# A change to a kernel

A Trainium2 kernel in Tile for eight cores. Each change is traced through the code before it is run; then its result is given, and at the end why.

## The reference

~~~python
import numpy as np
import jax
import jax.numpy as jnp
def _softmax(x, axis=-1):
    return jax.nn.softmax(x, axis=axis)
def _gelu(x):
    return jax.nn.gelu(x, approximate=True)
def _silu(x):
    return jax.nn.silu(x)
def _sigmoid(x):
    return jax.nn.sigmoid(x)
def _layernorm(x, axis=-1, eps=1e-05):
    m = jnp.mean(x, axis=axis, keepdims=True)
    v = jnp.var(x, axis=axis, keepdims=True)
    return (x - m) / jnp.sqrt(v + eps)
def _scatter_add(tgt, idx, src, axis=0):
    return tgt.at[idx].add(src)
def _segment_sum(src, seg, n):
    return jax.ops.segment_sum(src, seg, n)
kernel_name = 'mk_xattn_ffn_d1_seqx_r4_265f0b'
def setup_float32(seed: int=0):
    np.random.seed(seed)
    _w = jnp.asarray
    def _rec_inputs():
        import jax
        import jax.numpy as jnp
        _rk = jax.random.key(0)
        x = 7.22e-05 + 1 * jax.random.normal(jax.random.fold_in(_rk, 1), (8, 112, 512), jnp.float32)
        _lenS = 112 - jax.random.randint(jax.random.fold_in(_rk, 7), (8,), 0, max(1, 112 // 4) + 1, jnp.int32)
        _lenS2 = 375 - jax.random.randint(jax.random.fold_in(_rk, 8), (8,), 0, max(1, 375 // 4) + 1, jnp.int32)
        _ctx_512P = jax.random.normal(jax.random.fold_in(_rk, 11), (8, 16, 128), jnp.float32)
        _ctx_512c = jax.random.dirichlet(jax.random.fold_in(_rk, 511), 0.3 * jnp.ones((16,), jnp.float32), (8, 375))
        _ctx_512t = jnp.einsum('bsk,bkd->bsd', _ctx_512c, _ctx_512P)
        _ctx_512t = _ctx_512t * jax.lax.rsqrt(jnp.mean(jnp.square(_ctx_512t)) + 1e-12) * 0.953939
        ctx_512 = -0.000514642 + 1.00011 * (_ctx_512t + 0.3 * jax.random.normal(jax.random.fold_in(_rk, 611), (8, 375, 128), jnp.float32))
        return (x, ctx_512)
    x, ctx_512 = _rec_inputs()
    def _L0_xattn_setup():
        import jax, jax.numpy as jnp
        import numpy as np
        B, S, H, NH, L = (2, 512, 512, 16, 128)
        HD = H // NH
        key = jax.random.key(0)
        k1, k2, k3, k4, k5 = jax.random.split(key, 5)
        scale = 0.02
        return {'q': jax.random.normal(k1, (B, S, H), dtype=jnp.float32), 'latent_kv': jax.random.normal(k2, (B, S, L), dtype=jnp.float32), 'Wq': jax.random.normal(k3, (H, H), dtype=jnp.float32) * scale, 'Wkv_expand': jax.random.normal(k4, (2 * H, L), dtype=jnp.float32) * scale, 'Wout': jax.random.normal(k5, (H, H), dtype=jnp.float32) * scale}
    _L0_xattn_all = _L0_xattn_setup()
    _L0_xattn_in = {k: v for k, v in _L0_xattn_all.items() if k in ('Wq', 'Wkv_expand', 'Wout')}
    del _L0_xattn_all
    def _L0_ffn_setup():
        import jax, jax.numpy as jnp
        import numpy as np
        TOP_K = 2
        key = jax.random.key(0)
        ks = jax.random.split(key, 6)
        B, S, H, F, E = (1, 512, 512, 352, 8)
        Fs = 2 * F
        std = jnp.float32(0.02)
        return {'hidden_states': jax.random.normal(ks[0], (B, S, H), jnp.float32), 'gate_weight': jax.random.normal(ks[1], (E, H), jnp.float32) * std, 'gate_up_weights': jax.random.normal(ks[2], (E, 2 * F, H), jnp.float32) * std, 'down_weights': jax.random.normal(ks[3], (E, H, F), jnp.float32) * std, 'shared_gate_up': jax.random.normal(ks[4], (2 * Fs, H), jnp.float32) * std, 'shared_down': jax.random.normal(ks[5], (H, Fs), jnp.float32) * std}
    _L0_ffn_all = _L0_ffn_setup()
    _L0_ffn_in = {k: v for k, v in _L0_ffn_all.items() if k in ('gate_weight', 'gate_up_weights', 'down_weights', 'shared_gate_up', 'shared_down')}
    del _L0_ffn_all
    return {'x': x, 'ctx_512': ctx_512, 'L0_xattn_Wq': _L0_xattn_in['Wq'], 'L0_xattn_Wkv_expand': _L0_xattn_in['Wkv_expand'], 'L0_xattn_Wout': _L0_xattn_in['Wout'], 'L0_ffn_gate_weight': _L0_ffn_in['gate_weight'], 'L0_ffn_gate_up_weights': _L0_ffn_in['gate_up_weights'], 'L0_ffn_down_weights': _L0_ffn_in['down_weights'], 'L0_ffn_shared_gate_up': _L0_ffn_in['shared_gate_up'], 'L0_ffn_shared_down': _L0_ffn_in['shared_down']}
def reference_float32(x, ctx_512, L0_xattn_Wq, L0_xattn_Wkv_expand, L0_xattn_Wout, L0_ffn_gate_weight, L0_ffn_gate_up_weights, L0_ffn_down_weights, L0_ffn_shared_gate_up, L0_ffn_shared_down):
    import jax
    import jax.numpy as jnp
    def _L0_xattn_ref(q, latent_kv, Wq, Wkv_expand, Wout):
        import jax, jax.numpy as jnp
        import numpy as np
        B, S, H, NH, L = (2, 512, 512, 16, 128)
        HD = H // NH
        b, sq, _ = q.shape
        sk = latent_kv.shape[1]
        qp = q @ Wq.T
        kv = latent_kv @ Wkv_expand.T
        k, v = jnp.split(kv, 2, axis=-1)
        qh = qp.reshape(b, sq, NH, HD).transpose(0, 2, 1, 3)
        kh = k.reshape(b, sk, NH, HD).transpose(0, 2, 1, 3)
        vh = v.reshape(b, sk, NH, HD).transpose(0, 2, 1, 3)
        inv_sqrt_d = 1.0 / jnp.sqrt(jnp.float32(HD))
        scores = jnp.einsum('bhqd,bhkd->bhqk', qh, kh) * inv_sqrt_d
        causal = jnp.tril(jnp.ones((sq, sk), dtype=bool))
        scores = jnp.where(causal, scores, jnp.finfo(scores.dtype).min)
        attn = jax.nn.softmax(scores, axis=-1)
        out = jnp.einsum('bhqk,bhkd->bhqd', attn, vh)
        out = out.transpose(0, 2, 1, 3).reshape(b, sq, H)
        return out @ Wout.T
    def _L0_ffn_ref(hidden_states, gate_weight, gate_up_weights, down_weights, shared_gate_up, shared_down):
        import jax, jax.numpy as jnp
        import numpy as np
        TOP_K = 2
        B, S, H = hidden_states.shape
        E, twoF, _ = gate_up_weights.shape
        F = twoF // 2
        T = B * S
        x = hidden_states.reshape(T, H)
        logits = x @ gate_weight.T
        scores = jax.nn.softmax(logits, axis=-1)
        topk_w, topk_idx = jax.lax.top_k(scores, TOP_K)
        combine = jnp.zeros((T, E), x.dtype).at[jnp.arange(T)[:, None], topk_idx].add(topk_w)
        gu = jnp.einsum('th,efh->tef', x, gate_up_weights)
        act = jax.nn.silu(gu[..., :F]) * gu[..., F:]
        y = jnp.einsum('tef,te,ehf->th', act, combine, down_weights)
        Fs = shared_gate_up.shape[0] // 2
        sgu = x @ shared_gate_up.T
        sact = jax.nn.silu(sgu[:, :Fs]) * sgu[:, Fs:]
        y = y + sact @ shared_down.T
        return y.reshape(B, S, H)
    x = x + _L0_xattn_ref(_layernorm(x, axis=-1), ctx_512, L0_xattn_Wq, L0_xattn_Wkv_expand, L0_xattn_Wout)
    x = x + _L0_ffn_ref(_layernorm(x, axis=-1), L0_ffn_gate_weight, L0_ffn_gate_up_weights, L0_ffn_down_weights, L0_ffn_shared_gate_up, L0_ffn_shared_down)
    return x
_drawn_inputs = setup_float32
def setup_float32(seed=0):
    import zlib
    import numpy as np
    out = dict(_drawn_inputs(seed))
    spreads = {}
    factors = {'L0_xattn_Wq': 8.0,
     'L0_ffn_gate_weight': 5.505,
     'L0_ffn_gate_up_weights': 4.622,
     'L0_ffn_down_weights': 4.645,
     'L0_ffn_shared_gate_up': 3.661,
     'L0_ffn_shared_down': 3.662}
    for name, (base, spread) in spreads.items():
        noise = np.random.default_rng([zlib.crc32(name.encode()), seed]).standard_normal(out[name].shape)
        drawn = base * np.exp(spread * noise) if base else spread * noise
        out[name] = jnp.asarray(drawn.astype(out[name].dtype))
    for name, factor in factors.items():
        out[name] = (out[name] * factor).astype(out[name].dtype)
    return out
def setup_inputs():
    return {k: jnp.asarray(v).astype(jnp.bfloat16) for k, v in setup_float32(0).items()}
def reference(**inputs):
    out = reference_float32(**{k: v.astype(jnp.float32) for k, v in inputs.items()})
    return jax.tree.map(lambda v: v.astype(jnp.bfloat16), out)
~~~

## The kernel

This version passes the check below. Lines that stand in the diff are not repeated here, as marked.

~~~python
from concourse import mybir, bass
BF = mybir.dt.bfloat16
F32 = mybir.dt.float32
I32 = mybir.dt.int32
ACTF = mybir.ActivationFunctionType
ALU = mybir.AluOpType
AX = mybir.AxisListType
ET = mybir.EngineType
T = 112
H = 512
NH = 16
# ... lines 12 to 22 stand in the diff
NEG = -1e30
SCALE = 1.0 / (32.0 ** 0.5)
EPS = 1e-5
GROUPS = [list(range(8))]
ALL = ("core_a", "core_b", "hbm")
def input_shard_spec():
    return {
        "x": (ALL, None, None),
        "ctx_512": (ALL, None, None),
        "L0_ffn_gate_up_weights": (ALL, None, None),
        "L0_ffn_down_weights": (ALL, None, None),
        "L0_ffn_shared_gate_up": (ALL, None),
        "L0_ffn_shared_down": (None, ALL),
    }
def kernel(tc, ins, outs):
    nc = tc.nc
    out = outs[0]
    with tc.sbuf_pool(name="sb", bufs=1) as sb, tc.psum_pool(name="ps", bufs=1) as ps:
        _body(tc, nc, ins, out, sb, ps)
# ... lines 42 to 48 stand in the diff
        else:
            S.copy(o, i)
# ... lines 51 to 57 stand in the diff
    xn2 = sb.tile([T, H], BF, name="xn2")
# ... lines 59 to 70 stand in the diff
                        posm[:].unsqueeze(2).to_broadcast([T, E, CAP]), ALU.is_equal)
        return pm
    def fill(pm, snd):
        for k in range(4):
            d = bank(name="d")
            PE.matmul(d[:, 0:E * CAP], lhsT=xn2[:, k * 128:(k + 1) * 128], rhs=flat(pm[:]), start=True, stop=True)
            cast("sv"[k % 2], snd[:, :, k * CAP:(k + 1) * CAP],
                 d[:, 0:E * CAP].rearrange("p (a b) -> p a b", a=E))
    def pw_of(pm):
        pw = sb.tile([T, NT, E, SL], BF, name="pw", tag="pw", bufs=1)
        V.tensor_tensor(pw[:].rearrange("p t e a -> p e t a"), pm[:].rearrange("p e (t a) -> p e t a", t=NT),
                        comb[:].unsqueeze(2).unsqueeze(3).to_broadcast([T, E, NT, SL]), ALU.mult)
        return pw
# ... lines 84 to 124 stand in the diff
                                             repeat="R p f -> S p R f")
        cc.wait_inc(sem, inc, acquire=[gat[:, hf]])
    def store(hf):
        nc.sync.dma_start(out=out[:, :, hf * 256:(hf + 1) * 256].rearrange("b t h -> t b h"), in_=gat[:, hf])
    with tc.manual_schedule(engines={ET.PE, ET.Activation, ET.DVE, ET.SP}):
        x = sb.tile([T, H], BF, name="x")
        nc.sync.dma_start(out=x[:], in_=ins["x"][0])
        wq = sb.tile([128, 4, H], BF, name="wq")
        nc.sync.dma_start(out=wq[:], in_=ins["L0_xattn_Wq"].rearrange("(a p) l -> p a l", p=128))
        ctx = sb.tile([T, L], BF, name="ctx")
        nc.sync.dma_start(out=ctx[:], in_=ins["ctx_512"][0, 0:T, :])
        wkv = sb.tile([128, 4, 2, L], BF, name="wkv")
        nc.sync.dma_start(out=wkv[:], in_=ins["L0_xattn_Wkv_expand"].rearrange("(a p b) l -> p a b l", p=128, b=2))
        sgu = sb.tile([88, 2, H], BF, name="sgu")
        nc.sync.dma_start(out=sgu[:], in_=ins["L0_ffn_shared_gate_up"].rearrange("(a p) l -> p a l", p=88))
        sdn = sb.tile([128, 4, 88], BF, name="sdn")
        nc.sync.dma_start(out=sdn[:], in_=ins["L0_ffn_shared_down"].rearrange("(p a) l -> p a l", a=4))
        gw = sb.tile([E, H], BF, name="gw")
        nc.sync.dma_start(out=gw[:], in_=ins["L0_ffn_gate_weight"][:, :])
        wo = sb.tile([128, 4, H], BF, name="wo")
        nc.sync.dma_start(out=wo[:], in_=ins["L0_xattn_Wout"].rearrange("(a p) l -> p a l", p=128))
        wgu = sb.tile([128, 2, 3, H], BF, name="wgu")
        gu_in = ins["L0_ffn_gate_up_weights"][0].rearrange("(g f) h -> g f h", g=2)
        for g in range(2):
            nc.sync.dma_start(out=wgu[:, g, 0:2, :], in_=gu_in[g, 0:256, :].rearrange("(t p) h -> p t h", p=128))
        nc.sync.dma_start(out=wgu[0:96, :, 2, :], in_=gu_in[:, 256:352, :].rearrange("g p h -> p g h"))
        wdn = sb.tile([128, 4, F], BF, name="wdn")
        nc.sync.dma_start(out=wdn[:], in_=ins["L0_ffn_down_weights"][0].rearrange("(a p) l -> p a l", p=128))
        S.preload_act_table_set("natural_log_exp_and_others")
        G.memset(ident[:], 1.0)
        G.affine_select(out=ident[:], in_=ident[:], pattern=[[-1, 128]], compare_op=ALU.is_equal,
                        fill=0.0, base=0, channel_multiplier=1)
        epst = sb.tile([128, 1], F32, name="epst")
        G.memset(epst[:], EPS)
        mS = sb.tile([T, T], BF, name="mS")
        G.memset(mS[:], 0.0)
        G.affine_select(out=mS[:], in_=mS[:], pattern=[[-1, T]], compare_op=ALU.is_ge,
                        fill=NEG, base=0, channel_multiplier=1)
        vv = sb.tile([T, NH, 33], BF, name="vv")
        G.memset(vv[:, :, 32:33], 1.0)
        mT = sb.tile([T, T], BF, name="mT")
        G.memset(mT[:], 0.0)
        G.affine_select(out=mT[:], in_=mT[:], pattern=[[1, T]], compare_op=ALU.is_ge,
                        fill=NEG, base=0, channel_multiplier=-1)
        shw = sb.tile([128, 1216], BF, name="shw")
        G.memset(shw[:, 704:1216], 0.0)
        ones = sb.tile([T, 128], BF, name="ones")
        G.memset(ones[:], 1.0)
        up = sb.tile([T, T], BF, name="up")
# ... lines 174 to 189 stand in the diff
        mv1 = sb.tile([T, 2], F32, name="mv1")
        V.bn_aggr(mv1[:], st1[:])
        ln1 = sb.tile([T, 1], F32, name="ln1")
        S.activation(ln1[:], mv1[:, 1:2], ACTF.Ln, bias=epst[0:T, :])
        rs1 = sb.tile([T, 1], F32, name="rs1")
        S.activation(rs1[:], ln1[:], ACTF.Exp, scale=-0.5)
        xn = sb.tile([T, H], BF, name="xn")
        V.tensor_scalar(xn[:], x[:], mv1[:, 0:1], rs1[:], ALU.subtract, ALU.mult)
        tx = bank(BF, "tx")
        for k in range(4):
            PE.transpose(tx[:, k * T:(k + 1) * T], x[:, k * 128:(k + 1) * 128], ident[0:T, 0:T])
        xT = sb.tile([128, 4, T], BF, name="xT")
# ... lines 202 to 243 stand in the diff
                PE.matmul(qps[:, c * T:(c + 1) * T], lhsT=wqT[:, k, c].rearrange("p j d -> p (j d)"), rhs=xnT[:, k, :],
                          start=(k == 0 and c == 0), stop=(k == 3), skip_group_check=True)
        kps = bank(name="kps")
        for c in range(4):
            PE.matmul(kps[:, c * T:(c + 1) * T],
                      lhsT=wkT[:, c].rearrange("l j d b -> l (j d b)"),
                      rhs=ctxT[:], start=True, stop=True)
        qT = sb.tile([128, 4, T], BF, name="qT")
# ... lines 252 to 270 stand in the diff
        G.tensor_copy(ghl[:, 0, :], gcf[:])
        G.tensor_tensor(ghl[:, 1, :], gcf[:], ghl[:, 0, :], ALU.subtract)
        with tc.collective(replica_groups=GROUPS, shared_outs=[shT[:], rcv[:], yr[:], gat[:]], sems=6) as cc:
            inc = cc.remote_dma_broadcast_einops(shT[:], shw[:], remote_sem=cc.sems[0], repeat="R p f -> S p R f")
            cc.wait_inc(cc.sems[0], inc, acquire=[shT[:]])
            mSb = mS[:].unsqueeze(1).to_broadcast([T, 4, T])
            mTb = mT[:].unsqueeze(1).to_broadcast([T, 4, T])
            nm = sb.tile([T, 4, 4], BF, name="nm")
            sms, sts = {}, {}
            def smask(j, d, m, name):
                s = bank(name=name)
                d[j] = s[0:T, 0:4 * T].rearrange("p (a b) -> p a b", a=4)
                PE.matmul(d[j], lhsT=ident[0:T, 0:T], rhs=m, start=True, stop=False)
            def smax(j):
                for c in range(4):
                    PE.matmul(sms[j][:, c, :], lhsT=qT[32 * j:32 * j + 32, c, :], rhs=kT[32 * j:32 * j + 32, c, :],
                              start=False, stop=(c == 3))
                V.tensor_reduce(nm[:, j, :], sms[j], axis=AX.X, op=ALU.max, negate=True)
            def strans(j):
                for c in range(4):
                    PE.matmul(sts[j][:, c, :], lhsT=kT[32 * j:32 * j + 32, c, :], rhs=qT[32 * j:32 * j + 32, c, :],
                              start=False, stop=False)
            pT = sb.tile([T, 4, 4, T], BF, name="pT")
            def sexp(j):
                sv = sts[j]
                for c in range(4):
                    PE.matmul(sv[:, c, :], lhsT=nm[:, j, c:c + 1].to_broadcast([T, T]), rhs=ident[0:T, 0:T],
# ... lines 298 to 310 stand in the diff
            def ot(j, eng):
                tob = bank(BF, "tob")
                PE.transpose(tob[:, 0:T], on[:, j].rearrange("q c d -> q (c d)"), ident[0:T, 0:T])
                cast(eng, oT[:, j, :], tob[:, 0:T])
            def wotm(p):
                tw = bank(BF, "two")
                for jj in range(2):
                    for a in range(4):
                        j = 2 * p + jj
                        PE.transpose(tw[:, jj * 512 + a * 128: jj * 512 + (a + 1) * 128],
                                     wo[:, a, j * 128:(j + 1) * 128], ident[:])
                return tw
            def woe(eng, j, tw):
                cast(eng, woT[:, j, :], tw[:, (j % 2) * 512:(j % 2) * 512 + 512])
            ovs = {}
            def avm(j):
                ovs[j] = bank(name="ob")[0:T, 0:132].rearrange("q (c d) -> q c d", c=4)
                for c in range(4):
                    PE.matmul(ovs[j][:, c, :], lhsT=pT[:, j, c, :], rhs=vv[:, 4 * j + c, :], start=True, stop=True)
            def avn(j):
                ov = ovs[j]
                V.reciprocal(rd_[:, j, :], ov[:, :, 32])
                V.tensor_tensor(on[:, j], ov[:, :, 0:32], rd_[:, j, :].unsqueeze(2).to_broadcast([T, 4, 32]), ALU.mult)
            for j in range(3):
                smask(j, sms, mSb, "s")
            smax(0)
            smax(1)
# ... lines 338 to 363 stand in the diff
                    PE.transpose(tg[:, k * 16 + i * 8: k * 16 + i * 8 + 8], ghl[:, i, k * 128:(k + 1) * 128],
# ... lines 365 to 379 stand in the diff
                    PE.matmul(gwo_ps[:, m * 16:m * 16 + 16], lhsT=wo[:, a, m * 128:(m + 1) * 128],
                              rhs=gT[:, a].rearrange("p i e -> p (i e)"), start=(a == 0), stop=(a == 3))
# ... lines 382 to 416 stand in the diff
            S.activation(ln2[:], mv2[:, 1:2], ACTF.Ln, bias=epst[0:T, :])
            rs2 = sb.tile([T, 1], F32, name="rs2")
# ... lines 419 to 433 stand in the diff
            fill(pm, snd)
            inc = cc.remote_dma_broadcast_einops(rcv[:], snd[:], remote_sem=cc.sems[1], rearrange="R p S f -> S p R f")
            cc.wait_inc(cc.sems[1], inc, acquire=[rcv[:]])
            nb = sb.tile([T, 1], F32, name="nb")
            V.tensor_scalar(nb[:], m8[:, 0:1], rs2[:], -1.0, ALU.mult, ALU.mult)
            ex = sb.tile([T, E], F32, name="ex")
            sm = sb.tile([T, 1], F32, name="sm")
            S.activation(ex[:], lg[:], ACTF.Exp, bias=nb[:], scale=rs2[:], accum_out=sm[:])
            S.preload_act_table_set("silu_and_others")
            t2 = bank(BF, "t2")
            for k in range(4):
# ... lines 445 to 452 stand in the diff
            pw = pw_of(pm)
            tds = []
            for t in range(3):
                tw = bank(BF, "twd")
                for a in range(4):
                    PE.transpose(tw[0:FT[t], a * 128:(a + 1) * 128], wdn[:, a, FO[t]:FO[t] + FT[t]], ident[:])
                cast("vsv"[t], wdT[0:FT[t], t, :], tw[0:FT[t], 0:512])
            sact = sb.tile([88, 8, T], BF, name="sact")
            for i2 in range(2):
                gb = bank(name="sg")
                ub = bank(name="su")
                for i in range(4):
                    ii = 4 * i2 + i
                    for b, s0 in ((gb, 0), (ub, 4)):
                        for k in range(4):
                            o = k * 176 + 88 * (ii % 2)
                            PE.matmul(b[0:88, i * T:(i + 1) * T], lhsT=shT[:, s0 + ii // 2, o:o + 88], rhs=xn2T[:, k, :],
                                      start=(k == 0), stop=(k == 3))
                sg = sb.tile([88, 4 * T], F32, name="ssg", bufs=2)
                S.activation(sg[:], gb[0:88, 0:4 * T], ACTF.Silu)
# ... lines 473 to 528 stand in the diff
~~~

## The check

Each version is built for the chip and then run in the instruction-level simulator with its race detector on. The run must end, and the outputs must be finite and agree with the reference within bounds. A version can fail by a data race, a semaphore race, a deadlock, NaN or inf, wrong values, a read of memory that it has not written, or a refusal by the build. The simulator fills memory that was never written with NaN and refuses most reads of bytes that still belong to an earlier tile. Tile gives a tile its slot at its first write; tiles of one tag take their slots in the order in which the code first writes them, while other ready work may be reordered; a deadlock over slots is found when the kernel is built. The race detector takes semaphore waits and drains, with what follows from them, as order. Queue order serves between TensorE's matmuls and transposes, except in the row-tile case below; on another engine it does not order a compute instruction's write after an earlier compute instruction's read, whatever the distance. It also counts as data races, when nothing orders them, two engines on one PSUM bank and 32-partition quadrant, reads included; two matmuls from different row tiles of one tiling mode into one bank and quadrant; and two Pool instructions in which different Q7 cores both read or both write the same 16 partitions, the cores being counted from each operand's start partition. A wait on an engine's compute instruction covers its earlier compute instructions. Most reads of SBUF or PSUM bytes last written under another tensor's name are refused, padding included.

## Change 1, to the kernel above

~~~diff
--- before.py
+++ after.py
@@ -12,11 +12,12 @@
 L = 128
 F = 352
 E = 8
-SL = 14
-NT = 4
+SL = 16
+NT = 3
 CAP = SL * NT
-HS = CAP // 2
-NS = E * HS
+ROUNDS = 3
+OFF = 256.0
+PARTS = ((0, 2), (2, 3))
 PAY = 4 * CAP + 2
 FT = (128, 128, 96)
 FO = (0, 128, 256)
@@ -42,7 +43,7 @@
 def _body(tc, nc, ins, out, sb, ps):
     V, S, G, PE = nc.vector, nc.scalar, nc.gpsimd, nc.tensor
     def bank(dt=F32, name="bk"):
-        return ps.tile([128, 512 if dt == F32 else 1024], dt, name=name, tag="bank", bufs=7)
+        return ps.tile([128, 512 if dt == F32 else 1024], dt, name=name, tag="bank", bufs=8)
     def cast(eng, o, i):
         if eng == "v":
             V.tensor_copy(o, i)
@@ -51,7 +52,7 @@
     def flat(ap):
         return ap.rearrange("p a b -> p (a b)")
     rcv = sb.tile([128, E, PAY], BF, name="rcv")
-    yr = sb.tile([T, NT, H], BF, name="yr")
+    yr = sb.tile([128, NT, H], BF, name="yr")
     shT = sb.tile([128, 8, 1216], BF, name="shT")
     res = sb.tile([T, H], BF, name="res")
     gat = sb.tile([T, 2, 8, H // 2], BF, name="gat")
@@ -59,12 +60,11 @@
     mask = sb.tile([T, E], BF, name="mask")
     posm = sb.tile([T, E], BF, name="posm")
     comb = sb.tile([T, E], BF, name="comb")
-    x1 = ps.tile([128, 512], F32, name="x1")
     fli = sb.tile([1, 1], I32, name="fli")
     wguT = sb.tile([128, 4, 2, F], BF, name="wguT")
     wdT = sb.tile([128, 3, H], BF, name="wdT")
     ident = sb.tile([128, 128], BF, name="ident")
-    iot = sb.tile([T, 2, CAP], BF, name="iot")
+    iot = sb.tile([T, ROUNDS, CAP], BF, name="iot")
     def slots(rd):
         pm = sb.tile([T, E, CAP], BF, name="pm", tag="pm", bufs=1)
         V.tensor_tensor(pm[:], iot[:, rd, :].unsqueeze(1).to_broadcast([T, E, CAP]),
@@ -84,41 +84,40 @@
     def pw_transposed(pw):
         tp = bank(BF, "tp")
         for t in range(NT):
-            PE.transpose(tp[0:T, t * T:(t + 1) * T], pw[:, t, :, :].rearrange("p e a -> p (e a)"), ident[0:T, 0:T])
-        pwT = sb.tile([T, NT, T], BF, name="pwT", tag="pwT", bufs=1)
-        cast("s", flat(pwT[:]), tp[0:T, 0:NT * T])
+            PE.transpose(tp[:, t * T:(t + 1) * T], pw[:, t, :, :].rearrange("p e a -> p (e a)"), ident[0:T, 0:T])
+        pwT = sb.tile([128, NT, T], BF, name="pwT", tag="pwT", bufs=1)
+        cast("s", flat(pwT[:]), tp[:, 0:NT * T])
         return pwT
     def expert(hf, f):
+        lo, hi = PARTS[hf]
+        ns = E * (hi - lo) * SL
         rv = rcv[:, :, 0:4 * CAP].rearrange("p r (k s) -> p r k s", k=4)
         gu = bank(name="gu")
         for g in range(2):
             for k in range(4):
-                PE.matmul(gu[0:FT[f], g * NS:(g + 1) * NS].rearrange("p (a b) -> p a b", a=E),
+                PE.matmul(gu[0:FT[f], g * ns:(g + 1) * ns].rearrange("p (a b) -> p a b", a=E),
                           lhsT=wguT[:, k, g, FO[f]:FO[f] + FT[f]],
-                          rhs=rv[:, :, k, hf * HS:(hf + 1) * HS], start=(k == 0), stop=(k == 3))
-        sg = sb.tile([128, NS], F32, name="esg", tag="esg", bufs=3)
-        S.activation(sg[0:FT[f], :], gu[0:FT[f], 0:NS], ACTF.Silu)
+                          rhs=rv[:, :, k, lo * SL:hi * SL], start=(k == 0), stop=(k == 3))
+        sg = sb.tile([128, 2 * E * SL], F32, name="esg", tag="esg", bufs=3)
+        S.activation(sg[0:FT[f], 0:ns], gu[0:FT[f], 0:ns], ACTF.Silu)
         ac = sb.tile([128, 2, E, SL], BF, name="eac", tag="eac", bufs=6)
-        V.tensor_tensor(ac[0:FT[f]].rearrange("p t r a -> p r t a"),
-                        sg[0:FT[f], :].rearrange("p (r t a) -> p r t a", r=E, t=2),
-                        gu[0:FT[f], NS:2 * NS].rearrange("p (r t a) -> p r t a", r=E, t=2), ALU.mult)
+        V.tensor_tensor(ac[0:FT[f], 0:hi - lo].rearrange("p t r a -> p r t a"),
+                        sg[0:FT[f], 0:ns].rearrange("p (r t a) -> p r t a", r=E, a=SL),
+                        gu[0:FT[f], ns:2 * ns].rearrange("p (r t a) -> p r t a", r=E, a=SL), ALU.mult)
         return ac
     def down(t, acts, ysb):
         y = bank(name="y")
         for f in range(3):
-            PE.matmul(y[0:T, :], lhsT=acts[f][0:FT[f], t % 2, :, :].rearrange("p r a -> p (r a)"),
+            PE.matmul(y[:, :], lhsT=acts[f][0:FT[f], t % 2, :, :].rearrange("p r a -> p (r a)"),
                       rhs=wdT[0:FT[f], f, :], start=(f == 0), stop=(f == 2))
-        if t % 2 == 0:
-            cast("s", ysb[:, t, :], y[0:T, :])
-        else:
-            cast("v", ysb[:, t, 0:256], y[0:T, 0:256])
-            cast("s", ysb[:, t, 256:512], y[0:T, 256:512])
+        cast("svs"[t], ysb[:, t, :], y[:, :])
     def send_y(cc, sem, hf, ysb):
-        inc = cc.remote_dma_broadcast_einops(yr[:, 2 * hf:2 * hf + 2, :], ysb[:, 2 * hf:2 * hf + 2, :],
-                                             remote_sem=sem, rearrange="R (S a) t f -> S (R a) t f", sizes={"S": 8})
-        cc.wait_inc(sem, inc, acquire=[yr[:, 2 * hf:2 * hf + 2, :]])
-    def combine(pwT, t, lo, hi, last):
-        PE.matmul(x1[0:T, lo:hi], lhsT=pwT[:, t, :], rhs=yr[:, t, lo:hi], start=False, stop=last,
+        lo, hi = PARTS[hf]
+        inc = cc.remote_dma_broadcast_einops(yr[:, lo:hi, :], ysb[:, lo:hi, :], remote_sem=sem,
+                                             rearrange="R (S a) t f -> S (R a) t f", sizes={"S": 8})
+        cc.wait_inc(sem, inc, acquire=[yr[:, lo:hi, :]])
+    def combine(x1, pwT, t, hh, last):
+        PE.matmul(x1[hh], lhsT=pwT[:, t, :], rhs=yr[:, t, hh * 256:(hh + 1) * 256], start=False, stop=last,
                   skip_group_check=True)
     def gather(cc, sem, hf):
         inc = cc.remote_dma_broadcast_einops(gat[:, hf], res[:, hf * 256:(hf + 1) * 256], remote_sem=sem,
@@ -174,16 +173,17 @@
         G.memset(up[:], 1.0)
         G.affine_select(out=up[:], in_=up[:], pattern=[[1, T]], compare_op=ALU.is_gt,
                         fill=0.0, base=0, channel_multiplier=-1)
-        for rd in range(2):
-            G.iota(iot[:, rd, :], pattern=[[1, CAP]], base=-128 + rd * CAP, channel_multiplier=0,
+        for rd in range(ROUNDS):
+            G.iota(iot[:, rd, :], pattern=[[1, CAP]], base=-int(OFF) + rd * CAP, channel_multiplier=0,
                    allow_small_or_imprecise_dtypes=True)
         snd = sb.tile([128, E, PAY], BF, name="snd")
         G.memset(snd[:, :, 4 * CAP:PAY], 0.0)
         zz = sb.tile([128, 512], BF, name="zz")
         V.memset(zz[:], 0.0)
+        wm = bank(name="wm")
         def warm(n):
             for i in range(n):
-                PE.matmul(x1[:, :], lhsT=zz[:, 0:128], rhs=zz[:], start=True, stop=True)
+                PE.matmul(wm[:, :], lhsT=zz[:, 0:128], rhs=zz[:], start=True, stop=True)
         warm(4)
         st1 = sb.tile([T, 6], F32, name="st1")
         V.bn_stats(st1[:], x[:])
@@ -202,42 +202,44 @@
         cast("s", flat(xT[:]), tx[:, 0:4 * T])
         warm(2)
         wqT = sb.tile([128, 4, 4, 4, 32], BF, name="wqT")
-        def wqt(kk):
+        def wqt(k):
             tw = bank(BF, "tw")
-            for j in range(2):
-                for a in range(4):
-                    PE.transpose(tw[:, j * 512 + a * 128: j * 512 + (a + 1) * 128],
-                                 wq[:, a, (2 * kk + j) * 128:(2 * kk + j + 1) * 128], ident[:])
-            for j in range(2):
-                cast("vs"[j], wqT[:, 2 * kk + j].rearrange("p c j d -> p j c d"),
-                     tw[:, j * 512:(j + 1) * 512].rearrange("p (j c d) -> p j c d", j=4, c=4))
+            for a in range(4):
+                PE.transpose(tw[:, a * 128:(a + 1) * 128], wq[:, a, k * 128:(k + 1) * 128], ident[:])
+            cast("vs"[k % 2], wqT[:, k].rearrange("p c j d -> p j c d"),
+                 tw[:, 0:512].rearrange("p (j c d) -> p j c d", j=4, c=4))
         wqt(0)
+        wqt(1)
         txn = bank(BF, "txn")
         for k in range(4):
             PE.transpose(txn[:, k * T:(k + 1) * T], xn[:, k * 128:(k + 1) * 128], ident[0:T, 0:T])
+        xnT = sb.tile([128, 4, T], BF, name="xnT")
+        cast("v", flat(xnT[:]), txn[:, 0:4 * T])
+        wqt(2)
+        wqt(3)
         tb = bank(BF, "tb")
         PE.transpose(tb[:, 0:T], ctx[:], ident[0:T, 0:T])
-        wqt(1)
-        xnT = sb.tile([128, 4, T], BF, name="xnT")
-        cast("v", flat(xnT[:]), txn[:, 0:4 * T])
         ctxT = sb.tile([L, T], BF, name="ctxT")
         cast("s", ctxT[:], tb[:, 0:T])
-        gj = sb.tile([E, H], F32, name="gj")
-        gm = sb.tile([E, 1], F32, name="gm")
-        S.activation(gj[:], gw[:], ACTF.Identity, scale=1.0 / H, accum_out=gm[:])
-        tkv = bank(BF, "tkv")
+        tk = bank(BF, "tk")
         for a in range(2):
             for b in range(2):
-                PE.transpose(tkv[:, (2 * b + a) * 128:(2 * b + a + 1) * 128], wkv[:, a, b, :], ident[:])
-        for a in range(2, 4):
+                PE.transpose(tk[:, (2 * b + a) * 128:(2 * b + a + 1) * 128], wkv[:, a, b, :], ident[:])
+        tv = bank(BF, "tv")
+        for a in range(2):
             for b in range(2):
-                PE.transpose(tkv[:, (2 * a + b) * 128:(2 * a + b + 1) * 128], wkv[:, a, b, :], ident[:])
+                PE.transpose(tv[:, (2 * a + b) * 128:(2 * a + b + 1) * 128], wkv[:, 2 + a, b, :], ident[:])
         wkT = sb.tile([L, 4, 4, 16, 2], BF, name="wkT")
         for b in range(2):
             cast("v", wkT[:, :, :, :, b].rearrange("l c j d -> l j c d"),
-                 tkv[:, b * 256:(b + 1) * 256].rearrange("l (j c d) -> l j c d", j=4, c=4))
+                 tk[:, b * 256:(b + 1) * 256].rearrange("l (j c d) -> l j c d", j=4, c=4))
         wvT = sb.tile([L, 2, 2, 128], BF, name="wvT")
-        cast("s", wvT[:].rearrange("l a b p -> l (a b p)"), tkv[:, 512:1024])
+        cast("s", wvT[:].rearrange("l a b p -> l (a b p)"), tv[:, 0:512])
+        ts = bank(BF, "ts")
+        for k in range(4):
+            for r in range(2):
+                PE.transpose(ts[:, k * 176 + r * 88: k * 176 + r * 88 + 88], sgu[:, r, k * 128:(k + 1) * 128],
+                             ident[0:88, 0:88])
         qps = bank(name="qps")
         for k in range(4):
             for c in range(4):
@@ -252,19 +254,18 @@
         cast("v", flat(qT[:]), qps[:, 0:4 * T])
         kT = sb.tile([128, 4, T], BF, name="kT")
         cast("s", flat(kT[:]), kps[:, 0:4 * T])
-        ts = bank(BF, "ts")
-        for k in range(4):
-            for r in range(2):
-                PE.transpose(ts[:, k * 176 + r * 88: k * 176 + r * 88 + 88], sgu[:, r, k * 128:(k + 1) * 128],
-                             ident[0:88, 0:88])
+        vps = bank(name="vps")
+        PE.matmul(vps[0:T, :].rearrange("t (a p b) -> t a p b", a=2, p=128), lhsT=ctxT[:],
+                  rhs=wvT[:].rearrange("l a b p -> l a p b"), start=True, stop=True)
+        cast("s", vv[:, :, 0:32], vps[0:T, :].rearrange("t (h d) -> t h d", h=NH))
+        cast("s", shw[:, 0:704], ts[:, 0:704])
         ts2 = bank(BF, "ts2")
         for a in range(4):
             PE.transpose(ts2[0:88, a * 128:(a + 1) * 128], sdn[:, a, :], ident[:])
-        vps = bank(name="vps")
-        PE.matmul(vps[0:T, :].rearrange("t (a p b) -> t a p b", a=2, p=128), lhsT=ctxT[:],
-                  rhs=wvT[:].rearrange("l a b p -> l a p b"), start=True, stop=True)
-        cast("s", shw[:, 0:704], ts[:, 0:704])
         cast("s", shw[0:88, 704:1216], ts2[0:88, 0:512])
+        gj = sb.tile([E, H], F32, name="gj")
+        gm = sb.tile([E, 1], F32, name="gm")
+        S.activation(gj[:], gw[:], ACTF.Identity, scale=1.0 / H, accum_out=gm[:])
         gcf = sb.tile([E, H], F32, name="gcf")
         ghl = sb.tile([E, 2, H], BF, name="ghl")
         G.tensor_scalar(gcf[:], gw[:], gm[:], None, ALU.subtract)
@@ -298,13 +299,17 @@
                               start=False, stop=(c == 3))
                 S.activation(pT[:, j, :, :], sv, ACTF.Exp, scale=SCALE)
             woT = sb.tile([128, 4, H], BF, name="woT")
-            def wgut(k, eng):
+            def wgutm(k):
                 tw = bank(BF, "twg")
                 for g in range(2):
                     for t in range(3):
                         PE.transpose(tw[:, g * F + FO[t]: g * F + FO[t] + FT[t]],
                                      wgu[0:FT[t], g, t, k * 128:(k + 1) * 128], ident[0:FT[t], 0:FT[t]])
+                return tw
+            def wgute(eng, k, tw):
                 cast(eng, wguT[:, k, :, :].rearrange("p a b -> p (a b)"), tw[:, 0:2 * F])
+            def wgut(k, eng):
+                wgute(eng, k, wgutm(k))
             rd_ = sb.tile([T, 4, 4], F32, name="rd")
             on = sb.tile([T, 4, 4, 32], BF, name="on")
             oT = sb.tile([128, 4, T], BF, name="oT")
@@ -338,26 +343,27 @@
             smax(2)
             smask(3, sms, mSb, "s")
             smax(3)
-            cast("s", vv[:, :, 0:32], vps[0:T, :].rearrange("t (h d) -> t h d", h=NH))
             smask(0, sts, mTb, "st")
+            smask(1, sts, mTb, "st")
             strans(0)
+            strans(1)
             sexp(0)
-            smask(1, sts, mTb, "st")
-            strans(1)
             sexp(1)
             smask(2, sts, mTb, "st")
+            smask(3, sts, mTb, "st")
             strans(2)
+            strans(3)
             sexp(2)
-            smask(3, sts, mTb, "st")
-            strans(3)
             sexp(3)
-            two0 = wotm(0)
-            woe("v", 0, two0)
             avm(0)
             avn(0)
-            woe("v", 1, two0)
             avm(1)
             avn(1)
+            two0 = wotm(0)
+            avm(2)
+            avn(2)
+            woe("v", 0, two0)
+            ot(0, "v")
             tg = bank(BF, "tg")
             for k in range(4):
                 for i in range(2):
@@ -365,15 +371,15 @@
                                  ident[0:E, 0:E])
             gT = sb.tile([128, 4, 2, E], BF, name="gT")
             cast("s", gT[:].rearrange("p a b c -> p (a b c)"), tg[:, 0:64])
+            woe("s", 1, two0)
+            avm(3)
+            avn(3)
+            ot(1, "v")
             two1 = wotm(1)
             woe("s", 2, two1)
             woe("s", 3, two1)
-            avm(2)
-            ot(0, "v")
-            avn(2)
-            avm(3)
-            ot(1, "v")
-            avn(3)
+            ot(2, "v")
+            ot(3, "v")
             gwo_ps = bank(name="gwo_ps")
             for m in range(4):
                 for a in range(4):
@@ -382,35 +388,34 @@
             gwo = sb.tile([128, 4, E], BF, name="gwo")
             with nc.allow_low_precision(reason="one rounding of a sum of two"):
                 V.tensor_reduce(gwo[:], gwo_ps[:, 0:64].rearrange("p (m i e) -> p m e i", m=4, i=2), axis=AX.X, op=ALU.add)
-            PE.matmul(x1[0:T, :], lhsT=ident[0:T, 0:T], rhs=x[:], start=True, stop=False)
             lps = bank(name="lps")
             for k in range(4):
-                for i in range(2):
-                    PE.matmul(lps[0:T, 0:8], lhsT=xT[:, k, :], rhs=gT[:, k, i, :], start=(k == 0 and i == 0), stop=False)
-            ot(2, "v")
-            for j in range(2):
-                PE.matmul(lps[0:T, 0:8], lhsT=oT[:, j, :], rhs=gwo[:, j, :], start=False, stop=False)
-                PE.matmul(x1[0:T, :], lhsT=oT[:, j, :], rhs=woT[:, j, :], start=False, stop=False)
-            ot(3, "v")
-            PE.matmul(lps[0:T, 0:8], lhsT=oT[:, 2, :], rhs=gwo[:, 2, :], start=False, stop=False)
-            PE.matmul(x1[0:T, :], lhsT=oT[:, 2, :], rhs=woT[:, 2, :], start=False, stop=False)
-            wgut(0, "s")
-            PE.matmul(lps[0:T, 0:8], lhsT=oT[:, 3, :], rhs=gwo[:, 3, :], start=False, stop=True)
-            st2 = sb.tile([T, 2, 6], F32, name="st2")
+                PE.matmul(lps[0:T, 0:16], lhsT=xT[:, k, :], rhs=gT[:, k].rearrange("p i e -> p (i e)"),
+                          start=(k == 0), stop=False)
+            x1t = [bank(name="x1a"), bank(name="x1b")]
+            x1 = [t[0:T, 0:256] for t in x1t]
             for hh in range(2):
-                PE.matmul(x1[0:T, hh * 256:(hh + 1) * 256], lhsT=oT[:, 3, :], rhs=woT[:, 3, hh * 256:(hh + 1) * 256],
-                          start=False, stop=(hh == 1))
+                PE.matmul(x1[hh], lhsT=ident[0:T, 0:T], rhs=x[:, hh * 256:(hh + 1) * 256], start=True, stop=False)
+            for j in range(3):
+                for hh in range(2):
+                    PE.matmul(x1[hh], lhsT=oT[:, j, :], rhs=woT[:, j, hh * 256:(hh + 1) * 256], start=False, stop=False)
+            for j in range(4):
+                PE.matmul(lps[0:T, 0:8], lhsT=oT[:, j, :], rhs=gwo[:, j, :], start=False, stop=(j == 3))
+            for hh in range(2):
+                PE.matmul(x1[hh], lhsT=oT[:, 3, :], rhs=woT[:, 3, hh * 256:(hh + 1) * 256], start=False, stop=True)
             lg = sb.tile([T, E], F32, name="lg")
-            cast("s", lg[:], lps[0:T, 0:8])
-            wgut(1, "s")
-            V.bn_stats(st2[:, 0, :], x1[0:T, 0:256])
+            V.tensor_reduce(lg[:], lps[0:T, 0:16].rearrange("p (i e) -> p e i", i=2), axis=AX.X, op=ALU.add)
             m8 = sb.tile([T, E], F32, name="m8")
             V.max(m8[:], lg[:])
             V.tensor_scalar(mask[:], lg[:], m8[:, 1:2], None, ALU.is_ge)
+            wgut(0, "s")
             pps = bank(name="pps")
             PE.matmul(pps[0:T, 0:8], lhsT=up[:], rhs=mask[:], start=True, stop=True)
             PE.matmul(pps[:, 8:16], lhsT=ones[:], rhs=mask[:], start=True, stop=True)
-            V.bn_stats(st2[:, 1, :], x1[0:T, 256:512])
+            st2 = sb.tile([T, 2, 6], F32, name="st2")
+            V.bn_stats(st2[:, 0, :], x1[0])
+            V.bn_stats(st2[:, 1, :], x1[1])
+            wgut(1, "s")
             mv2 = sb.tile([T, 2], F32, name="mv2")
             V.bn_aggr(mv2[:], st2[:])
             ln2 = sb.tile([T, 1], F32, name="ln2")
@@ -419,15 +424,16 @@
             S.activation(rs2[:], ln2[:], ACTF.Exp, scale=-0.5)
             nmu = sb.tile([T, 1], F32, name="nmu")
             V.tensor_scalar(nmu[:], mv2[:, 0:1], -1.0, None, ALU.mult)
-            V.scalar_tensor_tensor(posm[:], mask[:], -128.0, pps[0:T, 0:8], ALU.mult, ALU.add)
+            V.scalar_tensor_tensor(posm[:], mask[:], -OFF, pps[0:T, 0:8], ALU.mult, ALU.add)
             pm = slots(0)
-            wm = bank(name="wm")
-            for i in range(6):
-                PE.matmul(wm[:, :], lhsT=zz[:, 0:128], rhs=zz[:], start=True, stop=True)
+            tw2 = wgutm(2)
+            tw3 = wgutm(3)
+            for i in range(2):
+                PE.matmul(lps[:, :], lhsT=zz[:, 0:128], rhs=zz[:], start=True, stop=True)
             nmr = sb.tile([T, 1], F32, name="nmr")
             S.activation(nmr[:], nmu[:], ACTF.Identity, scale=rs2[:])
-            V.tensor_scalar(xn2[:, 0:256], x1[0:T, 0:256], mv2[:, 0:1], rs2[:], ALU.subtract, ALU.mult)
-            S.activation(xn2[:, 256:512], x1[0:T, 256:512], ACTF.Identity, bias=nmr[:], scale=rs2[:])
+            V.tensor_scalar(xn2[:, 0:256], x1[0], mv2[:, 0:1], rs2[:], ALU.subtract, ALU.mult)
+            S.activation(xn2[:, 256:512], x1[1], ACTF.Identity, bias=nmr[:], scale=rs2[:])
             cnt = sb.tile([128, 1], F32, name="cnt")
             V.tensor_reduce(cnt[:], pps[:, 8:16], axis=AX.X, op=ALU.max)
             V.tensor_copy(snd[:, :, 4 * CAP:4 * CAP + 1], cnt[:].unsqueeze(1).to_broadcast([128, E, 1]))
@@ -445,8 +451,8 @@
                 PE.transpose(t2[:, k * T:(k + 1) * T], xn2[:, k * 128:(k + 1) * 128], ident[0:T, 0:T])
             xn2T = sb.tile([128, 4, T], BF, name="xn2T")
             cast("v", flat(xn2T[:]), t2[:, 0:4 * T])
-            wgut(2, "s")
-            wgut(3, "v")
+            wgute("s", 2, tw2)
+            wgute("v", 3, tw3)
             rsm = sb.tile([T, 1], F32, name="rsm")
             V.reciprocal(rsm[:], sm[:])
             V.scalar_tensor_tensor(comb[:], ex[:], rsm[:], mask[:], ALU.mult, ALU.mult)
@@ -473,56 +479,57 @@
                 V.tensor_tensor(flat(sact[:, 4 * i2:4 * i2 + 4, :]), sg[:], ub[0:88, 0:4 * T], ALU.mult)
                 if i2 == 0:
                     pwT = pw_transposed(pw)
-            ysb = sb.tile([T, NT, H], BF, name="ysb")
+            ysb = sb.tile([128, NT, H], BF, name="ysb")
             a0 = [expert(0, f) for f in range(3)]
             a1 = [expert(1, 0)]
             down(0, a0, ysb)
+            a1.append(expert(1, 1))
             down(1, a0, ysb)
             send_y(cc, cc.sems[2], 0, ysb)
-            a1 += [expert(1, 1), expert(1, 2)]
+            a1.append(expert(1, 2))
             def shdown(i):
-                PE.matmul(x1[0:T, :].rearrange("t (p a) -> t p a", a=4), lhsT=sact[:, i, :],
-                          rhs=shT[0:88, i, 704:1216].rearrange("f (a p) -> f p a", a=4), start=False, stop=False,
-                          skip_group_check=True)
+                for hh in range(2):
+                    PE.matmul(x1[hh].rearrange("t (a p) -> t a p", a=4), lhsT=sact[:, i, :],
+                              rhs=shT[0:88, i, 704:1216].rearrange("f (a h p) -> f h a p", a=4, h=2)[:, hh],
+                              start=False, stop=False, skip_group_check=True)
             shdown(0)
             shdown(1)
             down(2, a1, ysb)
-            down(3, a1, ysb)
             send_y(cc, cc.sems[3], 1, ysb)
             V.tensor_reduce(fli[:], rcv[0:1, :, 4 * CAP:4 * CAP + 1], axis=AX.XY, op=ALU.max)
             for i in range(2, 8):
                 shdown(i)
-            for t in range(2):
-                combine(pwT, t, 0, H, False)
             for hh in range(2):
-                for t in range(2, NT):
-                    combine(pwT, t, hh * 256, hh * 256 + 256, t == NT - 1)
-                cast("sv"[hh], res[:, hh * 256:(hh + 1) * 256], x1[0:T, hh * 256:(hh + 1) * 256])
+                for t in range(NT):
+                    combine(x1, pwT, t, hh, t == NT - 1)
+                cast("sv"[hh], res[:, hh * 256:(hh + 1) * 256], x1[hh])
                 gather(cc, cc.sems[4 + hh], hh)
                 store(hh)
     flag = nc.values_load(fli[0:1, 0:1], min_val=0, max_val=T)
     with tc.If(flag > CAP):
-        pm2 = slots(1)
         snd2 = sb.tile([128, E, PAY], BF, name="snd2")
+        ysb2 = sb.tile([128, NT, H], BF, name="ysb2")
         G.memset(snd2[:, :, 4 * CAP:PAY], 0.0)
-        fill(pm2, snd2)
-        pwT2 = pw_transposed(pw_of(pm2))
-        ysb2 = sb.tile([T, NT, H], BF, name="ysb2")
-        with tc.collective(replica_groups=GROUPS, shared_outs=[rcv[:], yr[:], gat[:]], sems=4) as c2:
-            inc = c2.remote_dma_broadcast_einops(rcv[:], snd2[:], remote_sem=c2.sems[0], rearrange="R p S f -> S p R f")
-            c2.wait_inc(c2.sems[0], inc, acquire=[rcv[:]])
+        for rd in range(1, ROUNDS):
+            pm2 = slots(rd)
+            fill(pm2, snd2)
+            pwT2 = pw_transposed(pw_of(pm2))
+            with tc.collective(replica_groups=GROUPS, shared_outs=[rcv[:], yr[:]], sems=3) as c2:
+                inc = c2.remote_dma_broadcast_einops(rcv[:], snd2[:], remote_sem=c2.sems[0],
+                                                     rearrange="R p S f -> S p R f")
+                c2.wait_inc(c2.sems[0], inc, acquire=[rcv[:]])
+                for hf, (lo, hi) in enumerate(PARTS):
+                    acts = [expert(hf, f) for f in range(3)]
+                    for t in range(lo, hi):
+                        down(t, acts, ysb2)
+                    send_y(c2, c2.sems[1 + hf], hf, ysb2)
+                for hh in range(2):
+                    for t in range(NT):
+                        combine(x1, pwT2, t, hh, t == NT - 1)
+        for hh in range(2):
+            cast("s", res[:, hh * 256:(hh + 1) * 256], x1[hh])
+        with tc.collective(replica_groups=GROUPS, shared_outs=[gat[:]], sems=2) as c3:
             for hf in range(2):
-                acts = [expert(hf, f) for f in range(3)]
-                down(2 * hf, acts, ysb2)
-                down(2 * hf + 1, acts, ysb2)
-                send_y(c2, c2.sems[1 + hf], hf, ysb2)
-            for t in range(NT):
-                combine(pwT2, t, 0, H, t == NT - 1)
-            cast("s", res[:], x1[0:T, :])
-            inc = 0
-            for hf in range(2):
-                inc += c2.remote_dma_broadcast_einops(gat[:, hf], res[:, hf * 256:(hf + 1) * 256],
-                                                      remote_sem=c2.sems[3], repeat="R p f -> S p R f")
-            c2.wait_inc(c2.sems[3], inc, acquire=[gat[:]])
+                gather(c3, c3.sems[hf], hf)
         for hf in range(2):
             store(hf)
~~~

### Trace

1. The diff, in order:
   - Constants: `SL` 16, `NT` 3, `CAP` 48, `PAY` 194, three rounds, `OFF` 256, `PARTS`.
   - Tag "bank" grows from 7 to 8 buffers, and the fixed PSUM tile `x1` goes.
   - `yr`, `pwT`, `ysb` get 128 partitions; `iot` gets three rounds.
   - `pw_transposed`, `expert`, `down`, `send_y`, `combine` are rewritten for these sizes.
   - `warm` uses a bank tile `wm`.
   - `wqt` is one chunk per bank; `tkv` splits into `tk` and `tv`; `ts`, `vps`, `gj` move.
   - `wgut` splits into `wgutm` and `wgute`; score and AV order changes.
   - `lps` widens to 16 columns; `x1` becomes two bank tiles of 256 columns.
   - `posm`, filler matmuls and `xn2` follow; `tw2`, `tw3` are held.
   - Main tail: `shdown` and `combine` work per half.
   - The `If` loops over rounds 1 and 2 and ends with collective `c3`.

2. Slots and offsets. The rounds hold 3 × 48 = 144 slots against at most 112 tokens. `posm` is −256 + position where masked, else position 0..111. `iot` runs from −256 to −113, so an unmasked token never matches. These integers have magnitude at most 256, which bf16 holds exactly. Closed by `base=-int(OFF) + rd * CAP`.

3. `expert`. For hf 0, ns = 8·2·16 = 256, so `gu` uses columns 0:256 and 256:512, exactly one bank. For hf 1, ns = 128 and the columns are 0:128 and 128:256. The `g` groups run one after the other, so the second `start` clears only bits of a finished group; the data stay, as the Trainium skill says under PSUM. `ac[..., 0:hi - lo]` writes index 0 only for hf 1, and `down(2)` reads `t % 2` = 0. Every byte read was written.

4. `down`, `send_y`, `combine`. The `(r a)` axis is 128, so `y[:, :]` fills 128 partitions and `cast("svs"[t], ...)` copies all of it. In `send_y`, S = 8 leaves a = 16 rows per sender, giving (R a) = 128 rows in `yr`. `combine` contracts 128 rows of `pwT` with 128 of `yr`. The transposes write `tp[:, t*T:(t+1)*T]`, 336 columns in all. The shapes agree.

5. Could eight shared banks deadlock? `wm` ends with `warm(2)`. Around the projections `ts` waits while `qps`, `kps` and `vps` come and go, well under eight. Around the second norm the tiles with later accesses are `lps`, `x1a`, `x1b`, `pps`, `tw2`, `tw3`: six. The filler write to `lps` needs no new slot. Each `d` of `fill` is consumed by its own cast, so two free slots suffice. Later `x1a` and `x1b` sit beside `tw2`, `tw3`, `t2`, then beside `twd`, and then beside `sg`, `su`, `tp`, `gu` or `y`. Every waiting tile has its readers earlier in the code, so no cycle shows.

6. `lps`. The first matmuls cover columns 0:16 with `start=(k == 0)`; the `gwo` matmuls add onto 0:8, whose bits are set. The reduce over `i` adds the low half of the gate from 8:16. `stop` falls only on 0:8; on hardware, the Trainium skill says, `last_mm` has no observable effect. The reduce has one PSUM input, which VectorE allows. The filler that overwrites `lps` follows the read of `lg` and depends on it through the tile.

7. `x1` halves. Each half opens with `ident` × `x` with `start=True` in its own bank, so neither start clears the other half's bits or those of `lps`. The later matmuls have `start=False` on set bits and add. Column c of half hh is hidden index hh·256 + c, as `x[:, hh * 256:(hh + 1) * 256]` fixes.

8. `shdown` must use the same column order. The load is `rearrange("(p a) l -> p a l", a=4)`, so `sdn[p, a, :]` is hidden row 4p + a. `PE.transpose(ts2[0:88, a * 128:(a + 1) * 128], sdn[:, a, :], ident[:])` puts that row in column a·128 + p. The cast to `shw[0:88, 704:1216]` and the broadcast to `shT` keep this order.

9. The new moving operand is `rearrange("f (a h p) -> f h a p", a=4, h=2)[:, hh]`, with p of size 64. Element (a, p) is column a·128 + hh·64 + p, thus hidden row 4(hh·64 + p) + a = hh·256 + 4p + a. Its place in the half must be 4p + a.

10. The output is `x1[hh].rearrange("t (a p) -> t a p", a=4)`, so element (a, p) lands at a·64 + p. Trips by hand: (0, 0) goes to column 0, which is right. (0, 1) belongs at 4 and lands at 1. (1, 0) belongs at 1 and lands at 64. (2, 10) belongs at 42 and lands at 138. (3, 63) lands at 255, which is right. Could a later line undo this? `combine` adds `wdT` columns, loaded by `"(a p) l -> p a l"` and transposed to a·128 + p, which is natural order. The residual and `woT` are natural too, and the cast to `res` and the store permute nothing. The old pair, `"t (p a) -> t p a"` with `"f (a p) -> f p a"`, put hidden row 4p + a at column 4p + a. So the whole shared-expert term is permuted inside each half of 256 columns.

11. Size of the error. `shdown(i)` runs for all eight i, on every core and for every token. The shared weights are scaled by about 3.66 each, so the term is a substantial part of the FFN output. Nearly all columns get another column's value, finite but wrong. Shapes and element counts agree at 4 × 64, so nothing in them gives the build cause to refuse it.

12. The remaining places. `PE.matmul` in `shdown` uses `skip_group_check=True` and adds onto set bits. In the `If`, `x1` is still held, and rounds 1 and 2 add to it with `start=False`. `fli` is a maximum over all senders in `rcv`, so every core takes the same branch. `c2` uses semaphores 0 to 2 of 3, `c3` 0 and 1 of 2. How a collective holds back a peer's next-round write into `rcv` is in unseen builder code; each round opens its own collective naming `rcv` and `yr` in `shared_outs`, and nothing printed shows a race. SBUF growth is a few KiB at most and needs no sum.

13. Weighing. No printed line shows a deadlock, an unwritten read or an illegal operand. The column permutation in `shdown` is certain on every schedule and reaches the output of every core. The forecast is finite output that disagrees with the reference.

Verdict before the run: it gives wrong values (chance of passing: 4 in 100).

### Result

The version gave wrong values.

~~~text
AssertionError: relative error 9.516823e-01 > 2e-2
assert 0.9516822844361096 < 0.02
~~~

## Trying a fix

Step 10 found this fault. The relative error 9.516823e-01 against the bound 2e-2 fits `shdown` adding hidden row hh·256 + 4p + a at column a·64 + p of `x1[hh]`. The output needs the `(p a)` split, with both operands walked in p, a order.

~~~diff
--- before.py
+++ after.py
@@ -490,6 +490,6 @@
             def shdown(i):
                 for hh in range(2):
-                    PE.matmul(x1[hh].rearrange("t (a p) -> t a p", a=4), lhsT=sact[:, i, :],
-                              rhs=shT[0:88, i, 704:1216].rearrange("f (a h p) -> f h a p", a=4, h=2)[:, hh],
+                    PE.matmul(x1[hh].rearrange("t (p a) -> t p a", a=4), lhsT=sact[:, i, :],
+                              rhs=shT[0:88, i, 704:1216].rearrange("f (a h p) -> f h p a", a=4, h=2)[:, hh],
                               start=False, stop=False, skip_group_check=True)
             shdown(0)
~~~

Element (p, a) is now read from column a·128 + hh·64 + p of the moving block and lands at 4p + a, its hidden index inside the half. Both views are 64 by 4, 256 columns, and the output run is contiguous, as before the change. No tile, slot or semaphore changes. A second fault hidden by the value error, such as one in the rewritten `If`, is the remaining risk. Chance of passing: 90 in 100.

The patched version passed the check.

The run confirms that `shdown` was the fault and that the rest of the change, as far as the check's inputs reach it, passes in the simulator; the patched version was not run on a chip. The patch cures the mapping and gives up nothing of the change. It reorders both views in one run, so no run shows that `f h p a` is needed: by the code, `"t (p a) -> t a p"` over the unchanged moving operand would make the same pairs. No other printed place shows the slip.

## Why change 1 failed

A matmul pairs the moving operand with its output element by element, so the output view has to put each element at the hidden index that the load gave it. For the shared-down weights that order comes from `rearrange("(p a) l -> p a l", a=4)`. Before the change, the output view `"t (p a) -> t p a"` and the moving view `"f (a p) -> f p a"` undid it together. The failing pair leaves the right value in only four of each half's 256 columns.

The rule is index arithmetic from the code. A chip would execute the same access patterns and give the same wrong sums (not run).

The trace in hindsight. Steps 8 to 10 decided it, and they hold on a recount, hand trips included.

The patched version's pass settles the doubts about bank slots, the `lps` sum and the combine shapes for the build and the simulator only. Step 12 left the ordering of repeated rounds on `rcv` to unseen builder code; whether the check's inputs enter the `If` is not shown. Step 5 counted slots only at selected points of the code. Step 11 judged the error's size without computing it.

To carry over. When the output view or the moving view of a matmul is rewritten, compute for a few elements the hidden index that the load and transposes gave the operand and the column where the output view puts it. Matching shapes do not show matching order.
